# A change to a kernel

A Trainium2 kernel in raw Bass. Each change is traced through the code before it is run; then its result is given, and at the end why.

## The inputs

From the reference program:

~~~python
kernel_name = 'mk_recurrent_d1_jaxref_r8_e8dd9a'
~~~

The reference program's inputs, by name, type and shape:

~~~text
L0_attn_x: float32 [2, 2048, 128]
L0_attn_time_decay: float32 [16, 1]
L0_attn_time_first: float32 [16, 1]
L0_attn_time_mix: float32 [1, 1, 128]
L0_attn_Wk: float32 [128, 128]
L0_attn_Wv: float32 [128, 128]
L0_attn_Wr: float32 [128, 128]
L0_attn_Wo: float32 [128, 128]
L0_ffn_Wg: float32 [128, 8]
L0_ffn_bg: float32 [8]
L0_ffn_W1: float32 [8, 128, 512]
L0_ffn_b1: float32 [8, 512]
L0_ffn_W2: float32 [8, 512, 128]
L0_ffn_b2: float32 [8, 128]
~~~

## The kernel

This version passes the check below. Parts that the changes do not touch are left out, as marked.

~~~python
from contextlib import ExitStack
import concourse.bass as bass
from concourse import mybir
F32 = mybir.dt.float32
BF16 = mybir.dt.bfloat16
F16 = mybir.dt.float16
I32 = mybir.dt.int32
ALU = mybir.AluOpType
ACT = mybir.ActivationFunctionType
AX = mybir.AxisListType
P = 128
BATCH, T = 2, 2048
TOK = BATCH * T
NT = TOK // P
BLK = 512
TPB = BLK // P
NB = TOK // BLK
NBB = NB // BATCH
HEADS = 16
HEAD = P // HEADS
E = 8
HID = 512
HC = HID // P
RING = 8
OUT_RING = 16
HELD = NT
SCATTER_LAG = 5
LAG = 2
POOL_SUMS = (1, 3, 5)
DEEP = LAG + 1
W1_RING = 4
BATCHES = [(0, 1), (1, 2)] + [(n, n + 2) for n in range(2, NT, 2)]
AHEAD = 3
TURN_AT = [0] * NT
for m, (first, end) in enumerate(BATCHES[1:], 1):
    TURN_AT[max(m - 1, first - AHEAD)] = m
BATCH_OF = [m for m, (first, end) in enumerate(BATCHES) for _ in range(first, end)]
SLOTS = NT + E - 1
TURNS = -(-SLOTS // RING)
NS = TURNS * RING
GROUP = 8
SPARE = NS * P
XLOADS = NB
STAT = 6
LN_EPS = 1e-5
K_EPS = 1e-16
K_CLAMP = 60.0
INV_AFTER = 2 * NBB
EARLY = 3 * NBB
LATE = BATCH * 3 * NBB - EARLY
EXP_AFTER = 9
WARM_UP = 46
TAYLOR = 9
SMALL_DECAY = 0.5
ROUND = 12582912.0
HALF_STEP = 127.0 / 256.0
BQ = E * HC
BK = 3 * BQ
class Steps:
    def __init__(self, eng, sem):
        self.eng, self.sem, self.n = eng, sem, 0
    def link(self, ins, meanwhile=None):
        ins.then_inc(self.sem, 1)
        self.n = self.n + 1
        if meanwhile:
            meanwhile()
        self.eng.wait_ge(self.sem, self.n)
class Picks:
    def __init__(self, eng, name, table, top):
        self.eng, self.name, self.table, self.top = eng, name, table, top
        self.regs, self.vals = [], []
    def fetch_for(self, n):
        if n % GROUP or n >= NS:
            return
        m = n // GROUP
        if m >= 2:
            for r in self.regs[m - 2]:
                self.eng.free_register(r)
        regs = [self.eng.alloc_register(f"{self.name}_{n + i}") for i in range(GROUP)]
        self.eng.load(regs, self.table[0:1, n:n + GROUP])
        self.regs.append(regs)
        self.vals += [self.eng.snap(r, donate=True, min_val=0, max_val=self.top) for r in regs]
    def of(self, n):
        return self.vals[n]
def mixture_kernel(nc, x, time_decay, time_first, time_mix, Wk, Wv, Wr, Wo, Wg, bg, W1, b1, W2, b2, out):
    ctx = ExitStack()
    with ctx:
        def sb(name, shape, dt=F32):
            return ctx.enter_context(nc.sbuf_tensor(name, shape, dt))
        def bank(name):
            return ctx.enter_context(nc.psum_tensor(name, [P, BLK], F32))
        def sem(name):
            return ctx.enter_context(nc.semaphore(name))
        xn_rows = nc.dram_tensor("xn_rows", [TOK, P], F32).ap()
        g_rows = nc.dram_tensor("g_rows", [TOK + SPARE, P], F32).ap()
        x_sb = sb("x_sb", [P, NT, P])
        xn_sb = sb("xn_sb", [P, NT, P])
        xnT = sb("xnT", [P, BATCH, T + 1])
# ... lines 99 to 105 left out
        w2 = sb("w2", [P, E * HC, P])
        w2_e = w2[:, :, :].rearrange("p (e c) d -> p e (c d)", c=HC)
        wnat = sb("wnat", [P, 4, P])
        wT = sb("wT", [P, 4, P])
        wg = sb("wg", [P, E])
        wgpad = sb("wgpad", [P, TPB, P + 32])
        bgp = sb("bgp", [P, 1])
        lgT = sb("lgT", [P, BATCH, BLK])
        b1_nat = sb("b1_nat", [BQ, P])
        b2_nat = sb("b2_nat", [BK, P])
        b2_rest = sb("b2_rest", [BK, 2, P])
        b2_part = sb("b2_part", [BK, 3, P], BF16)
        b2_rows = sb("b2_rows", [BK, P], BF16)
# ... lines 119 to 135 left out
        ident = sb("ident", [P, P])
# ... lines 137 to 147 left out
        rstd = sb("rstd", [P, NT])
        newt = sb("newt", [P, NT])
        nbias = sb("nbias", [P, NT])
        lmax = sb("lmax", [P, NT])
        first = sb("first", [P, E])
        wsel = sb("wsel", [P, BATCH, NT // 2, E])
# ... lines 154 to 160 left out
        all_on = sb("all_on", [P, E * NT // 2])
# ... lines 162 to 181 left out
        pad_f = sb("pad_f", [P, NS])
        gidx = sb("gidx", [P, NT], I32)
        sidx = sb("sidx", [P, NS], I32)
        lgT_f = lgT[:, :, :].rearrange("p b t -> p (b t)")
        ecmp, match, rcmp = (lgT_f[:, m * NS * E:m * NS * E + n * E].rearrange("p (n e) -> p n e", e=E)
                             for m, n in enumerate((NS, NS, NT)))
        esum = sb("esum", [P, NS])
        etab = sb("etab", [P, NS], I32)
# ... lines 190 to 203 left out
        psX, psH0, psH1, psT0, psT1, psY, psS, psG = [bank(f"ps{i}") for i in range(8)]
        decay_ps, num = psG[:, 0:1], psG[:, 1:BLK]
        psT = [psT0, psT1]
        psH = [psH0, psH1, psT0]
        psK = [psY, psH0, psH1]
        psL = [psH0, psH1]
        psB = [psG, psS]
        psR, psW = psX, psY
        ld_x = [sem(f"ld_x{j}") for j in range(XLOADS)]
        ld_proj = sem("ld_proj")
        ld_small = sem("ld_small")
        ld_w1 = sem("ld_w1")
        ld_w2 = sem("ld_w2")
        ld_dec = sem("ld_dec")
        ld_bias = sem("ld_bias")
# ... lines 219 to 224 left out
        bias_ready = sem("bias_ready")
# ... lines 226 to 233 left out
        ln_ready = sem("ln_ready")
        xn_pool = sem("xn_pool")
        xn_dve = sem("xn_dve")
        xn_act = sem("xn_act")
        xn_stored = sem("xn_stored")
        xnT_ps = sem("xnT_ps")
        xnT_ready = sem("xnT_ready")
        mixed_a = sem("mixed_a")
        xm_ready = sem("xm_ready")
        wg_ready = sem("wg_ready")
        ld_bg = sem("ld_bg")
        logits_ps = sem("logits_ps")
        lg_ready = sem("lg_ready")
        eps_ready = sem("eps_ready")
        gates = sem("gates")
        oh_ready = sem("oh_ready")
# ... lines 250 to 280 left out
        NCONST = 17
        KVR = [(w, c) for b in range(BATCH) for w in range(3) for c in range(b * NBB, (b + 1) * NBB)]
        AFTER_KVR = {pair: m + 1 for m, pair in enumerate(KVR)}
        bank_of = lambda m: psK[m % 3] if m < EARLY else psS
        Y_BANK = [(psY, psT1)[n % 2] if n < LATE + 2 else (psS, psY, psT1)[n % 3] for n in range(SLOTS)]
        Y_LAST = [max([m for m in range(n) if Y_BANK[m] is Y_BANK[n]], default=-1) for n in range(SLOTS)]
        S_BANK = [psG, psX] + [psH[n % DEEP] for n in range(SLOTS - DEEP, SLOTS)] + Y_BANK[SLOTS - DEEP:]
# ... lines 288 to 291 left out
        every = lambda a, j: a.rearrange("p (q j) -> p j q", j=TPB)[:, j, :]
        HALF = HN = NT // 2
        block = ctx.enter_context(nc.Block())
        @block.sync
        def _(sp):
            for j in range(XLOADS):
                sp.dma_start(x_sb[:, j * TPB:(j + 1) * TPB, :], x_v[:, j, :, :]).then_inc(ld_x[j], 16)
            for t, w in enumerate((Wk, Wv, Wr, Wo)):
                sp.dma_start(wnat[:, t, :], w).then_inc(ld_proj, 16)
            sp.wait_ge(bias_clear, 1)
            for j in range(TPB):
                sp.dma_start(bgp[j * 32:j * 32 + E, :], bg.rearrange("(e o) -> e o", o=1)).then_inc(ld_bg, 16)
            sp.dma_start(b1_nat[:, :], b1.rearrange("e (c h) -> (e c) h", h=P)).then_inc(ld_bias, 16)
            for j in range(3):
                sp.dma_start(b2_nat[j * BQ:j * BQ + E, :], b2).then_inc(ld_bias, 16)
            sp.wait_ge(ld_small, 16 * 2)
            sp.wait_ge(ld_proj, 16 * 4)
            sp.wait_ge(ld_bias, 16 * 4)
            sp.dma_start(w1[:, :, :], W1.rearrange("e d h -> d e h")).then_inc(ld_w1, 16)
            sp.dma_start(w2[:, :, :], W2.rearrange("e (c p) d -> p (e c) d", p=P)).then_inc(ld_w2, 16)
            for b in range(BATCH):
                sp.wait_ge(xn_pool, NBB * (b + 1))
                sp.wait_ge(xn_dve, NBB * (b + 1))
                sp.wait_ge(xn_act, NBB * (b + 1))
                sp.dma_start(xn_v[:, b * NBB:(b + 1) * NBB, :, :],
                             xn_sb[:, b * HALF:(b + 1) * HALF, :].rearrange("p (c j) d -> p c j d", j=TPB)
                             ).then_inc(xn_stored, 16)
            sp.wait_ge(experts_ready, 1)
            sp.wait_ge(ld_w1, 16)
            experts = Picks(sp, "sp_expert", etab, E - 1)
            for n in range(SLOTS):
                experts.fetch_for(n)
                if n >= W1_RING:
                    sp.wait_ge(hid_ps, n - W1_RING + 1)
                sp.dma_start(w1e[n % W1_RING], w1[:, bass.ds(experts.of(n), 1), :].rearrange("p o h -> p (o h)")
                             ).then_inc(w1e_in[n % W1_RING], 16)
            for j in range(OUT_RING):
                sp.wait_ge(scattered[j], 16 * len(range(j, SLOTS, OUT_RING)))
            sp.wait_ge(rw_ready, NB)
            for c in range(NB):
                tiles = slice(c * TPB, (c + 1) * TPB)
                sp.dma_start(g_sb[:, tiles, :], g_v[:, c, :, :]).then_inc(g_loaded[c], 16)
            for c in range(NB):
                if c in POOL_SUMS:
                    sp.wait_ge(out_pool, POOL_SUMS.index(c) + 1)
                else:
                    sp.wait_ge(out_dve, len([m for m in range(c + 1) if m not in POOL_SUMS]))
                sp.dma_start(out_v[:, c, :, :],
                             g_sb[:, c * TPB:(c + 1) * TPB, :]).then_inc(stored, 16)
            sp.wait_ge(stored, 16 * NB)
        @block.gpsimd
        def _(pool):
# ... lines 344 to 347 left out
            step.link(g.memset(ident[:, :], 0.0))
            g.affine_select(out=ident[:, :], in_=ident[:, :], compare_op=ALU.not_equal, fill=1.0, base=0,
                            pattern=[[-1, P]], channel_multiplier=1).then_inc(consts, 1)
            g.memset(bgp[:, :], 0.0)
            g.memset(b2_nat[:, :], 0.0).then_inc(bias_clear, 1)
            step.link(g.memset(wgpad[:, :, :], 0.0))
            step.link(g.memset(before_q[:, :], 0.0))
            g.affine_select(out=before_q[:, :], in_=before_q[:, :], compare_op=ALU.is_gt, fill=-1.0 / P, base=0,
                            pattern=[[1, P]], channel_multiplier=-1).then_inc(consts, 1)
            g.memset(ones_q[:, :], 1.0 / P).then_inc(consts, 1)
            step.link(g.memset(keep[:, :], 1.0))
            g.memset(keep[:, :].rearrange("p (b k) -> p b k", b=BATCH)[:, :, 0], 0.0).then_inc(consts, 1)
            g.memset(all_on[:, :], 1.0).then_inc(consts, 1)
            g.memset(xnT[:, :, 0], 0.0).then_inc(consts, 1)
            for n in range(1, TAYLOR + 1):
                last = g.memset(minus_over_n[:, n - 1:n], -1.0 / n)
            last.then_inc(consts, 1)
            g.iota(first[:, :], pattern=[[-1, E]], base=E, channel_multiplier=0,
                   allow_small_or_imprecise_dtypes=True).then_inc(consts, 1)
            step.link(g.iota(iota_f[:, :], pattern=[[1, P]], base=0, channel_multiplier=0,
                             allow_small_or_imprecise_dtypes=True))
            g.tensor_scalar(iota_q[:, :], iota_f[:, :], -1.0 / P, None, ALU.mult).then_inc(consts, 1)
            step.link(g.iota(iota_s[:, :], pattern=[[1, NS]], base=0, channel_multiplier=0,
                             allow_small_or_imprecise_dtypes=True))
            g.tensor_copy(iota_sh[:, :], iota_s[:, 0:NT]).then_inc(consts, 1)
            g.iota(turn[:, :, :], pattern=[[1, NS], [-1, E - 1]], base=0, channel_multiplier=0,
                   allow_small_or_imprecise_dtypes=True).then_inc(consts, 1)
            g.iota(ranks_e[:, :], pattern=[[-1, E]], base=E - 1, channel_multiplier=0,
                   allow_small_or_imprecise_dtypes=True).then_inc(consts, 1)
            step.link(g.iota(row_at[:, :], pattern=[[P, NT]], base=0, channel_multiplier=1,
                             allow_small_or_imprecise_dtypes=True))
            g.tensor_scalar(row_at[:, :], row_at[:, :], 1.0 / P, None, ALU.mult).then_inc(consts, 1)
            g.memset(rexp[:, :], -1.0).then_inc(consts, 1)
            g.memset(tok1[:, :], 0.0).then_inc(consts, 1)
            step.link(g.iota(tokc[:, :].rearrange("p (c j) -> p c j", j=TPB), pattern=[[BLK, NB], [1, TPB]],
                             base=-TOK // 2, channel_multiplier=TPB,
                             allow_small_or_imprecise_dtypes=True))
            g.tensor_copy(tokc_h[:, :, :], tokc[:, :].unsqueeze(2).to_broadcast([P, NT, 2])).then_inc(consts, 1)
            g.iota(padrow[:, :], pattern=[[P, NS]], base=TOK + 1, channel_multiplier=1,
                   allow_small_or_imprecise_dtypes=True).then_inc(consts, 1)
            g.memset(zk[:, :], 0.0).then_inc(consts, 1)
            pool.wait_ge(ld_small, 16 * 2)
            g.tensor_copy(wgpad[:, :, 0:E], wg[:, :].unsqueeze(1).to_broadcast([P, TPB, E])).then_inc(wg_ready, 1)
            pool.wait_ge(dec_ready, 1)
            step.link(g.tensor_scalar(ydec[:, :], dec[:, :], SMALL_DECAY, None, ALU.min))
            g.tensor_scalar(small[:, :], dec[:, :], SMALL_DECAY, None, ALU.is_le)
# ... lines 394 to 398 left out
            g.tensor_tensor(ser[:, :], ser[:, :], small[:, :], ALU.mult)
            step.link(g.tensor_tensor(a_exp[:, :], a_exp[:, :], large[:, :], ALU.mult))
            g.tensor_tensor(a[:, :], a_exp[:, :], ser[:, :], ALU.add).then_inc(decay_ready, 1)
            for k in range(NB):
                if k % NBB == 0:
                    pool.wait_ge(ln_ready, k // NBB + 1)
                for j in range(2):
                    n = k * TPB + j
                    last = g.tensor_scalar(xn_sb[:, n, :], x_sb[:, n, :], rstd[:, n:n + 1], nbias[:, n:n + 1],
                                           ALU.mult, ALU.add)
                last.then_inc(xn_pool, 1)
            def gather(s):
                j = s % RING
                if s >= RING:
                    pool.wait_ge(xgT_ps, BATCH_OF[s - RING] + 1)
                g.indirect_dma_start(xg[j][:, :], None, xn_rows,
                                     bass.IndirectOffsetOnAxis(gidx[:, s:s + 1], 0)).then_inc(gathered[j], 16)
            def scatter(s):
                j = s % OUT_RING
                pool.wait_ge(g_ready, s + 1)
                g.indirect_dma_start(g_rows, bass.IndirectOffsetOnAxis(sidx[:, s:s + 1], 0), gout[j][:, :],
                                     None).then_inc(scattered[j], 16)
            pool.wait_ge(gidx_ready, 1)
            pool.wait_ge(xn_stored, 16 * BATCH)
            for s in range(RING):
                gather(s)
            pool.wait_ge(idx_ready, 1)
            for s in range(SLOTS + SCATTER_LAG):
                if s + RING < NT:
# ... lines 428 to 430 left out
            for c in POOL_SUMS:
                cols = slice(c * TPB, (c + 1) * TPB)
                pool.wait_ge(prod_ready, c + 1)
                g.tensor_tensor(g_sb[:, cols, :], g_sb[:, cols, :], x_sb[:, cols, :], ALU.add).then_inc(out_pool, 1)
        @block.vector
        def _(dve):
# ... lines 437 to 439 left out
            def stats_tile():
                n = with_stats[0]
                with_stats[0] += 1
                if n % (NT // XLOADS) == 0:
                    dve.wait_ge(ld_x[n // (NT // XLOADS)], 16)
                return v.bn_stats(stats[:, n, :], x_sb[:, n, :])
            def finish_stats(h, go_on):
                t = slice(h * HALF, (h + 1) * HALF)
                v.tensor_tensor(msum[:, t], stats[:, t, 1], stats[:, t, 4], ALU.add)
                step.link(v.tensor_tensor(mdif[:, t], stats[:, t, 1], stats[:, t, 4], ALU.subtract))
                v.tensor_tensor(var[:, t], stats[:, t, 2], stats[:, t, 5], ALU.add)
                step.link(v.scalar_tensor_tensor(out=newt[:, t], in0=mdif[:, t], scalar=0.25, in1=mdif[:, t],
                                                 op0=ALU.mult, op1=ALU.mult), go_on)
                v.scalar_tensor_tensor(out=var[:, t], in0=var[:, t], scalar=1.0 / P, in1=newt[:, t],
                                       op0=ALU.mult, op1=ALU.add).then_inc(var_ready, 1)
                go_on()
                go_on()
                dve.wait_ge(var_ready, h + 1)
                dve.wait_ge(std_ready, h + 1)
                step.link(v.reciprocal(rstd[:, t], std[:, t]), go_on)
                step.link(v.tensor_tensor(newt[:, t], rstd[:, t], rstd[:, t], ALU.mult), go_on)
                step.link(v.scalar_tensor_tensor(out=newt[:, t], in0=var[:, t], scalar=LN_EPS, in1=newt[:, t],
                                                 op0=ALU.add, op1=ALU.mult), go_on)
                step.link(v.tensor_scalar(newt[:, t], newt[:, t], -0.5, 1.5, ALU.mult, ALU.add), go_on)
                step.link(v.tensor_tensor(rstd[:, t], rstd[:, t], newt[:, t], ALU.mult), go_on)
                v.scalar_tensor_tensor(out=nbias[:, t], in0=msum[:, t], scalar=-0.5, in1=rstd[:, t],
                                       op0=ALU.mult, op1=ALU.mult).then_inc(ln_ready, 1)
                go_on()
                dve.wait_ge(ln_ready, h + 1)
            own_tiles = [n for n in range(NT) if n % TPB == 3]
            def normalise_tile():
                n = own_tiles[normalised[0]]
                normalised[0] += 1
                v.tensor_scalar(xn_sb[:, n, :], x_sb[:, n, :], rstd[:, n:n + 1], nbias[:, n:n + 1],
                                ALU.mult, ALU.add).then_inc(xn_dve, 1)
            def normalise_first_half():
                if normalised[0] < len(own_tiles) // 2:
                    normalise_tile()
            def mix_shifted(k):
                dve.wait_ge(mixed_a, k + 1)
                b, c = divmod(k, NBB)
                if c:
                    dve.wait_ge(xnT_ready, k + 1)
                v.scalar_tensor_tensor(out=xmT[:, k * BLK:(k + 1) * BLK], in0=xnT[:, b, c * BLK:(c + 1) * BLK],
                                       scalar=omt[:, 0:1], in1=xmT[:, k * BLK:(k + 1) * BLK],
                                       op0=ALU.mult, op1=ALU.add).then_inc(xm_ready, 1)
            while with_stats[0] < HALF - TPB:
                stats_tile()
            dve.wait_ge(ld_small, 16 * 2)
            v.tensor_scalar(omt[:, :], tmix[:, :], -1.0, 1.0, ALU.mult, ALU.add).then_inc(omt_ready, 1)
            while with_stats[0] < HALF:
                last = stats_tile()
            step.link(last)
            finish_stats(0, go_on=stats_tile)
            for _ in range(len(own_tiles) // 4):
                normalise_tile()
            while with_stats[0] < NT:
                last = stats_tile()
            step.link(last)
            finish_stats(1, go_on=normalise_first_half)
            while normalised[0] < len(own_tiles):
                normalise_tile()
            def pick_experts(h):
                t = slice(h * HN, (h + 1) * HN)
                logit = psB[h][:, :].rearrange("p (i j c) -> p j i c", i=TPB, j=NBB)[:, :, :, 0:E]
                grid = lambda a: a.rearrange("p (j i) -> p j i", i=TPB).unsqueeze(3).to_broadcast([P, NBB, TPB, E])
                dve.wait_ge(gates, h + 1)
                step.link(v.tensor_reduce(lmax[:, t].rearrange("p (j i) -> p j i", i=TPB), logit, AX.X, ALU.max))
                step.link(v.tensor_tensor(wsel[:, h, :, :].rearrange("p (j i) e -> p j i e", i=TPB), logit,
                                          grid(lmax[:, t]), ALU.is_equal))
                step.link(v.tensor_tensor(wsel[:, h, :, :], wsel[:, h, :, :],
                                          first[:, :].unsqueeze(1).to_broadcast([P, HN, E]), ALU.mult))
                step.link(v.tensor_reduce(wmax[:, t], wsel[:, h, :, :], AX.X, ALU.max))
                step.link(v.tensor_tensor(oh[:, h, :, :].rearrange("p e n -> p n e"), wsel[:, h, :, :],
                                          wmax[:, t].unsqueeze(2).to_broadcast([P, HN, E]), ALU.is_equal))
                v.tensor_tensor_scan(cum[:, h, :, :].rearrange("p e n -> p (e n)"),
                                     all_on[:, :],
                                     oh[:, h, :, :].rearrange("p e n -> p (e n)"), 0.0,
                                     ALU.mult, ALU.add).then_inc(oh_ready, 1)
# ... lines 519 to 533 left out
            def rows_onehot(n0, n1):
                shape = [P, n1 - n0, P // 2, 2]
                return v.tensor_tensor(grid_of(ohlo[:, n0:n1, :]), pairs(iota_q[:, :]).to_broadcast(shape),
                                       lo_h[:, n0:n1, :].unsqueeze(2).to_broadcast(shape), ALU.is_equal)
            def split_bias():
                dve.wait_ge(ld_bias, 16 * 4)
                step.link(v.tensor_copy(b2_part[:, 0, :], b2_nat[:, :]))
                step.link(v.tensor_tensor(b2_rest[:, 0, :], b2_nat[:, :], b2_part[:, 0, :], ALU.subtract))
                step.link(v.tensor_copy(b2_part[:, 1, :], b2_rest[:, 0, :]))
                step.link(v.tensor_tensor(b2_rest[:, 1, :], b2_rest[:, 0, :], b2_part[:, 1, :], ALU.subtract))
                step.link(v.tensor_copy(b2_part[:, 2, :], b2_rest[:, 1, :]))
                for j in range(3):
                    rows = slice(j * BQ, (j + 1) * BQ)
                    last = v.tensor_copy(b2_rows[rows, :], b2_part[rows, j, :])
                last.then_inc(bias_ready, 1)
            dve.wait_ge(omt_ready, 1)
            mix_shifted(0)
            mix_shifted(1)
            split_bias()
            pick_experts(0)
            mix_shifted(2)
            mix_shifted(3)
# ... lines 556 to 561 left out
            v.tensor_tensor(grid_of(ohhi), grid_of(is_hi), tokc_h[:, :, :].unsqueeze(2).to_broadcast(shape), ALU.mult)
            rows_onehot(0, HN).then_inc(onehots, 1)
            rows_onehot(HN, HN + HN // 2).then_inc(onehots, 1)
            rows_onehot(HN + HN // 2, NT).then_inc(onehots, 1)
            def diagonal(a):
                return bass.AP(a, 0, [[NS + E - 1, P], [1, NS], [1, E]])
            def cap_keys(b):
                here = slice(b * T, (b + 1) * T)
                dve.wait_ge(kvr_out, AFTER_KVR[0, (b + 1) * NBB - 1])
                v.tensor_scalar(kT[:, here], kT[:, here], K_CLAMP, None, ALU.min).then_inc(k_capped, 1)
            v.tensor_copy(ends[:, :], psR[:, NT * E:NT * E + E])
            step.link(v.tensor_scalar(ends_in[:, :], psR[:, NT * E:NT * E + E], NT - 0.5, None, ALU.min))
# ... lines 574 to 576 left out
            inv = psG[:, 0:NT]
            v.tensor_scalar(gidx[:, :], inv, float(TOK // 2), None, ALU.add).then_inc(gidx_ready, 1)
            dve.wait_ge(turns_ready, 1)
            step.link(v.tensor_reduce(esum[:, :], ecmp[:, :, 0:E - 1], AX.X, ALU.add))
            v.tensor_copy(etab[:, :], esum[:, :]).then_inc(experts_ready, 1)
            v.tensor_tensor(ttab[:, :], iota_s[:, :], esum[:, :], ALU.subtract).then_inc(held_ready, 1)
            v.tensor_scalar(tok1[:, E - 1:E - 1 + NT], inv, float(TOK // 2 + 1), None, ALU.add)
            step.link(v.tensor_tensor(rcmp[:, :, :], row_at[:, :].unsqueeze(2).to_broadcast([P, NT, E]),
# ... lines 585 to 598 left out
            def attend(q):
# ... lines 600 to 621 left out
                dve.wait_ge(dve_step, n0 + SCAN_K)
                v.tensor_tensor(den[:, :], kef[:, here], zk[:, 0:BLK], ALU.add).then_inc(dve_step, 1)
                dve.wait_ge(dve_step, n0 + SCAN_KV)
                v.scalar_tensor_tensor(out=now, in0=num[:, BLK - 2:BLK - 1], scalar=a[:, 0:1], in1=vT[:, c1 - 1:c1],
# ... lines 626 to 631 left out
                v.scalar_tensor_tensor(out=num, in0=vT[:, c0 + 1:c1], scalar=ef[:, 0:1],
                                       in1=num, op0=ALU.mult, op1=ALU.add).then_inc(dve_step, 1)
                v.reciprocal(rden[:, 0:BLK // 2], den[:, 0:BLK // 2]).then_inc(dve_step, 1)
                dve.wait_ge(dve_step, n0 + NUM)
                v.scalar_tensor_tensor(out=num, in0=rT[:, c0 + 1:c1], scalar=1.0, in1=num,
# ... lines 637 to 669 left out
        def _(act):
            s = nc.scalar
            act.dma_start(tdec[:, :], time_decay.to_broadcast([HEADS, HEAD])).then_inc(ld_dec, 16)
            act.dma_start(tfir[:, :], time_first.to_broadcast([HEADS, HEAD])).then_inc(ld_dec, 16)
            act.dma_start(tmix[:, :], time_mix.rearrange("a b d -> d (a b)")).then_inc(ld_small, 16)
            act.dma_start(wg[:, :], Wg).then_inc(ld_small, 16)
            def deviation(h):
                t = slice(h * HALF, (h + 1) * HALF)
                act.wait_ge(var_ready, h + 1)
                s.activation(std[:, t], var[:, t], ACT.Sqrt, bias=eps[:, 0:1]).then_inc(std_ready, 1)
            act.wait_ge(consts, 1)
            for j in range(3):
                rows = slice(j * BQ, (j + 1) * BQ)
                s.copy(sel[rows, :, :], ident[rows, j * BQ:j * BQ + E].unsqueeze(2).to_broadcast([BQ, E, P])
                       ).then_inc(sel_ready, 1)
            act.wait_ge(ld_dec, 16 * 2)
            s.activation(dec[:, :], tdec[:, :], ACT.Exp).then_inc(act_step, 1)
            s.activation(ef[:, :], tfir[:, :], ACT.Exp).then_inc(act_step, 1)
            act.wait_ge(act_step, 1)
            s.activation(a_exp[:, :], dec[:, :], ACT.Exp, scale=-1.0).then_inc(dec_ready, 1)
            def normalise(k):
                n = k * TPB + 2
                act.wait_ge(ln_ready, k // NBB + 1)
                s.activation(xn_sb[:, n, :], x_sb[:, n, :], ACT.Identity, bias=nbias[:, n:n + 1],
                             scale=rstd[:, n:n + 1]).then_inc(xn_act, 1)
            def copy_xnT(k):
                b, c = divmod(k, NBB)
                act.wait_ge(xnT_ps, k + 1)
                s.copy(xnT[:, b, 1 + c * BLK:1 + (c + 1) * BLK], psT[k % 2][:, :]).then_inc(xnT_ready, 1)
            def mix_here(k):
                b, c = divmod(k, NBB)
                act.wait_ge(xnT_ready, k + 1)
                s.mul(xmT[:, k * BLK:(k + 1) * BLK], xnT[:, b, 1 + c * BLK:1 + (c + 1) * BLK],
                      tmix[:, 0:1]).then_inc(mixed_a, 1)
            def copy_logits(h):
                act.wait_ge(logits_ps, h + 1)
                s.activation(lgT[:, h, :], psL[h][:, :], ACT.Identity, bias=bgp[:, 0:1]).then_inc(lg_ready, 1)
            act.wait_ge(eps_ready, 1)
            s.activation(sqrt_eps[:, :], eps[:, :], ACT.Sqrt)
            deviation(0)
            for k in range(NBB):
                normalise(k)
            copy_xnT(0)
            deviation(1)
            copy_xnT(1)
            act.wait_ge(ld_small, 16 * 2)
            mix_here(0)
            copy_xnT(2)
            mix_here(1)
            copy_xnT(3)
            for k in range(NBB, NB):
                normalise(k)
            act.wait_ge(ld_bg, 16 * TPB)
            copy_logits(0)
            copy_xnT(4)
            mix_here(2)
            copy_xnT(5)
            copy_xnT(6)
            mix_here(3)
            copy_xnT(7)
            mix_here(4)
            copy_logits(1)
            act.wait_ge(wT_ps, 1)
            s.copy(wT[:, :, :].rearrange("p t d -> p (t d)"), psW[:, :]).then_inc(wT_ready, 1)
            act.wait_ge(b1T_ps, 1)
            s.copy(b1T[:, :], psT1[:, 0:BQ]).then_inc(b1T_ready, 1)
            def exp_k(q):
                here = slice(q * BLK, (q + 1) * BLK)
                act.wait_ge(k_capped, q // NBB + 1)
                s.activation(kT[:, here], kT[:, here], ACT.Exp).then_inc(k_ready, 1)
            experts = Picks(act, "act_expert", etab, E - 1)
            def copy_xgT(m):
                first, end = BATCHES[m]
                act.wait_ge(xgT_ps, m + 1)
                s.copy(xgT[:, first % HELD:first % HELD + end - first, :].rearrange("p n t -> p (n t)"),
                       psX[:, 0:(end - first) * P]).then_inc(layer1_in, 1)
            def relu(n):
                act.wait_ge(hid_ps, n + 1)
                for c in range(HC):
                    cols = slice(c * P, (c + 1) * P)
                    last = s.activation(hidT[n % DEEP][:, cols], psH[n % DEEP][:, cols], ACT.Relu,
                                        bias=b1T_e[:, bass.ds(experts.of(n), 1), c:c + 1].rearrange("p o c -> p (o c)"))
                last.then_inc(hid_ready, 1)
            def copy_y(n):
                act.wait_ge(y_ps, n + 1)
                if n >= OUT_RING:
                    act.wait_ge(scattered[n % OUT_RING], 16 * (n // OUT_RING))
                s.copy(gout[n % OUT_RING][:, :], Y_BANK[n][:, 0:P]).then_inc(g_ready, 1)
            def copy_kvr(m):
                t, c = KVR[m]
                here = slice(c * BLK, (c + 1) * BLK)
                act.wait_ge(kvr_ps, m + 1)
                ps = bank_of(m)
                if t < 2:
                    s.copy((kT, vT)[t][:, here], ps[:, :]).then_inc(kvr_out, 1)
                else:
                    s.activation(rT[:, here], ps[:, :], ACT.Tanh, scale=0.5).then_inc(kvr_out, 1)
            for m in range(INV_AFTER):
                copy_kvr(m)
# ... lines 769 to 776 left out
            exp_k(1)
            act.wait_ge(experts_ready, 1)
            act.wait_ge(b1T_ready, 1)
            act.wait_ge(inv_ps, 1)
            act.wait_ge(xn_stored, 16 * BATCH)
            experts.fetch_for(0)
            for n in range(SLOTS):
# ... lines 784 to 800 left out
            for c in range(NB):
                cols = slice(c * TPB, (c + 1) * TPB)
                act.wait_ge(g_loaded[c], 16)
                s.activation(g_sb[:, cols, :], g_sb[:, cols, :], ACT.Silu).then_inc(gated, 1)
        @block.tensor
        def _(pe):
# ... lines 807 to 809 left out
                t.matmul(psS[:, :], ones[:, :], ones[:, 0:1].to_broadcast([P, BLK]), start=True, stop=True)
            pe.wait_ge(consts, NCONST)
            def transposes(k):
                pe.wait_ge(xn_pool, k + 1)
                pe.wait_ge(xn_act, k + 1)
                pe.wait_ge(xn_dve, k + 1)
                if k >= 2:
                    pe.wait_ge(xnT_ready, k - 1)
                for j in range(TPB):
                    last = t.transpose(every(psT[k % 2][:, :], j), xn_sb[:, k * TPB + j, :], ident[:, :])
                last.then_inc(xnT_ps, 1)
            def logits(k):
                h, j = divmod(k, NBB)
                if k == 0:
                    pe.wait_ge(wg_ready, 1)
                pe.wait_ge(xnT_ready, k + 1)
                last = t.matmul(psL[h][:, :], wgpad[:, :, :].rearrange("p j c -> p (j c)")[:, j * P:(j + 1) * P],
                                xnT[:, h, 1 + j * BLK:1 + (j + 1) * BLK], start=j == 0, stop=j == NBB - 1)
                if j == NBB - 1:
                    last.then_inc(logits_ps, 1)
            def logits_by_token(h):
                pe.wait_ge(lg_ready, h + 1)
                for i in range(TPB):
                    last = t.transpose(psB[h][:, i * P:(i + 1) * P], every(lgT[:, h, :], i), ident[:, :])
                last.then_inc(gates, 1)
            def ranks():
                EN = E * NT // 2
                flat = lambda a: a[:, h, :, :].rearrange("p e n -> p (e n)")
                upto = lambda b, e0, e1: cum[:, b, e0:e1, NT // 2 - 1]
                pe.wait_ge(oh_ready, 2)
                for h in range(BATCH):
                    here = psR[:, h * EN:(h + 1) * EN]
                    t.matmul(here, ones_q[:, :], flat(cum), start=True, stop=False)
                    t.matmul(here, before_q[:, :], flat(oh), start=False, stop=False)
                    if h:
                        t.matmul(here, ones_q[:, :], upto(0, 0, E).unsqueeze(2).to_broadcast([P, E, NT // 2]),
                                 start=False, stop=True)
                    else:
                        t.matmul(psR[:, NT // 2:EN], ones_q[:, :],
                                 upto(1, 0, E - 1).unsqueeze(2).to_broadcast([P, E - 1, NT // 2]),
                                 start=False, stop=True)
                t.matmul(psR[:, 2 * EN:2 * EN + E], ones_q[:, :], upto(0, 0, E), start=True, stop=False)
                last = t.matmul(psR[:, 2 * EN:2 * EN + E], ones_q[:, :], upto(1, 0, E), start=False, stop=True)
                last.then_inc(rank_ps, 1)
            def kvr(m):
                w, c = KVR[m]
                if m > EARLY:
                    pe.wait_ge(kvr_out, m)
                elif 3 <= m < EARLY:
                    pe.wait_ge(kvr_out, m - 2)
                pe.wait_ge(xm_ready, c + 1)
                last = t.matmul(bank_of(m)[:, :], wT[:, w, :], xmT[:, c * BLK:(c + 1) * BLK], start=True, stop=True)
                last.then_inc(kvr_ps, 1)
# ... lines 863 to 868 left out
            logits(2)
            logits(3)
            transposes(4)
            logits_by_token(0)
            transposes(5)
            logits(4)
            transposes(6)
# ... lines 876 to 880 left out
            for m in range(4):
                last = t.transpose(psW[:, m * P:(m + 1) * P], wnat[:, m, :], ident[:, :])
            last.then_inc(wT_ps, 1)
            logits_by_token(1)
            pe.wait_ge(xnT_ready, NB)
            pe.wait_ge(ld_bias, 16 * 4)
            t.transpose(psT1[:, 0:BQ], b1_nat[:, :], ident[0:BQ, 0:BQ]).then_inc(b1T_ps, 1)
            pe.wait_ge(wT_ready, 1)
            for m in range(3):
# ... lines 890 to 898 left out
            def transpose_rows(m):
                first, end = BATCHES[m]
                if m:
                    pe.wait_ge(layer1_in, m)
                for n in range(first, end):
                    pe.wait_ge(gathered[n % RING], 16 * (n // RING + 1))
                    last = t.transpose(psX[:, (n - first) * P:(n - first + 1) * P], xg[n % RING][:, :], ident[:, :])
                last.then_inc(xgT_ps, 1)
            def layer1(n):
                pe.wait_ge(layer1_in, BATCH_OF[min(n, NT - 1)] + 1)
                pe.wait_ge(w1e_in[n % W1_RING], 16 * (n // W1_RING + 1))
                for c in range(HC):
                    cols = slice(c * P, (c + 1) * P)
                    last = t.matmul(psH[n % DEEP][:, cols], w1e[n % W1_RING][:, cols],
                                    xgT[:, bass.ds(held.of(n), 1), :].rearrange("p o t -> p (o t)"),
                                    start=True, stop=True)
                last.then_inc(hid_ps, 1)
# ... lines 916 to 930 left out
            def project(q):
                pe.wait_ge(rw_ready, q + 1)
                if q == 0:
                    pe.wait_ge(rw_ready, NB)
                elif q == 1:
                    pe.wait_ge(layer1_in, len(BATCHES))
                elif q > NB - 1 - DEEP:
                    pe.wait_ge(g_ready, SLOTS - NB + q + 1)
                for j in range(TPB):
                    last = t.matmul(S_BANK[q][:, j * P:(j + 1) * P], every(rw[q], j), wT[:, 3, :],
                                    start=True, stop=True)
                last.then_inc(s_ps, 1)
# ... lines 943 to 947 left out
            pe.wait_ge(experts_ready, 1)
            pe.wait_ge(bias_ready, 1)
            pe.wait_ge(sel_ready, 3)
            pe.wait_ge(ld_w2, 16)
            experts.fetch_for(0)
            pe.wait_ge(held_ready, 1)
# ... lines 954 to 974 left out
_INS = ['L0_attn_x', 'L0_attn_time_decay', 'L0_attn_time_first', 'L0_attn_time_mix', 'L0_attn_Wk', 'L0_attn_Wv',
        'L0_attn_Wr', 'L0_attn_Wo', 'L0_ffn_Wg', 'L0_ffn_bg', 'L0_ffn_W1', 'L0_ffn_b1', 'L0_ffn_W2', 'L0_ffn_b2']
def kernel(**inputs):
# ... lines 978 to 983 left out
    for name in _INS:
        arr = _np.ascontiguousarray(inputs[name])
        arrays[f"in_{name}"] = arr
        args.append(nc.dram_tensor(f"in_{name}", arr.shape, _mybir.dt.from_np(arr.dtype), kind="ExternalInput").ap())
    args.append(nc.dram_tensor("out_x", (BATCH, T, P), F32, kind="ExternalOutput").ap())
# ... lines 989 to 992 left out
~~~

## The check

Each version is built for the chip and then run in the instruction-level simulator with its race detector on. The run must end, and the outputs must be finite and agree with the reference within bounds. A version can fail by a data race, a semaphore race, a deadlock, NaN or inf, wrong values, a read of memory that it has not written, or a refusal by the build. The simulator fills memory that was never written with NaN and refuses most reads of bytes that still belong to an earlier tile.

## Change 1, to the kernel above

~~~diff
--- before.py
+++ after.py
@@ -51,11 +51,16 @@
 EXP_AFTER = 9
 WARM_UP = 46
 TAYLOR = 9
+POOL_TILES = [(0, 1)] * NBB + [(0,)] * NBB
+DVE_TILES = [(3,)] * 2 + [()] * 2 + [(1, 3)] * NBB
+ACT_TILES = [(2,)] * 2 + [(2, 3)] * 2 + [(2,)] * NBB
 SMALL_DECAY = 0.5
 ROUND = 12582912.0
 HALF_STEP = 127.0 / 256.0
 BQ = E * HC
 BK = 3 * BQ
+def tiles_upto(tiles, k):
+    return sum(len(tiles[m]) for m in range(k + 1))
 class Steps:
     def __init__(self, eng, sem):
         self.eng, self.sem, self.n = eng, sem, 0
@@ -108,9 +113,8 @@
         wnat = sb("wnat", [P, 4, P])
         wT = sb("wT", [P, 4, P])
         wg = sb("wg", [P, E])
-        wgpad = sb("wgpad", [P, TPB, P + 32])
-        bgp = sb("bgp", [P, 1])
-        lgT = sb("lgT", [P, BATCH, BLK])
+        bg_row = sb("bg_row", [1, E])
+        tabs = sb("tabs", [P, BATCH * BLK])
         b1_nat = sb("b1_nat", [BQ, P])
         b2_nat = sb("b2_nat", [BK, P])
         b2_rest = sb("b2_rest", [BK, 2, P])
@@ -182,8 +186,7 @@
         pad_f = sb("pad_f", [P, NS])
         gidx = sb("gidx", [P, NT], I32)
         sidx = sb("sidx", [P, NS], I32)
-        lgT_f = lgT[:, :, :].rearrange("p b t -> p (b t)")
-        ecmp, match, rcmp = (lgT_f[:, m * NS * E:m * NS * E + n * E].rearrange("p (n e) -> p n e", e=E)
+        ecmp, match, rcmp = (tabs[:, m * NS * E:m * NS * E + n * E].rearrange("p (n e) -> p n e", e=E)
                              for m, n in enumerate((NS, NS, NT)))
         esum = sb("esum", [P, NS])
         etab = sb("etab", [P, NS], I32)
@@ -206,7 +209,6 @@
         psT = [psT0, psT1]
         psH = [psH0, psH1, psT0]
         psK = [psY, psH0, psH1]
-        psL = [psH0, psH1]
         psB = [psG, psS]
         psR, psW = psX, psY
         ld_x = [sem(f"ld_x{j}") for j in range(XLOADS)]
@@ -240,10 +242,7 @@
         xnT_ready = sem("xnT_ready")
         mixed_a = sem("mixed_a")
         xm_ready = sem("xm_ready")
-        wg_ready = sem("wg_ready")
         ld_bg = sem("ld_bg")
-        logits_ps = sem("logits_ps")
-        lg_ready = sem("lg_ready")
         eps_ready = sem("eps_ready")
         gates = sem("gates")
         oh_ready = sem("oh_ready")
@@ -299,8 +298,7 @@
             for t, w in enumerate((Wk, Wv, Wr, Wo)):
                 sp.dma_start(wnat[:, t, :], w).then_inc(ld_proj, 16)
             sp.wait_ge(bias_clear, 1)
-            for j in range(TPB):
-                sp.dma_start(bgp[j * 32:j * 32 + E, :], bg.rearrange("(e o) -> e o", o=1)).then_inc(ld_bg, 16)
+            sp.dma_start(bg_row[:, :], bg.rearrange("(o e) -> o e", o=1)).then_inc(ld_bg, 16)
             sp.dma_start(b1_nat[:, :], b1.rearrange("e (c h) -> (e c) h", h=P)).then_inc(ld_bias, 16)
             for j in range(3):
                 sp.dma_start(b2_nat[j * BQ:j * BQ + E, :], b2).then_inc(ld_bias, 16)
@@ -308,14 +306,14 @@
             sp.wait_ge(ld_proj, 16 * 4)
             sp.wait_ge(ld_bias, 16 * 4)
             sp.dma_start(w1[:, :, :], W1.rearrange("e d h -> d e h")).then_inc(ld_w1, 16)
-            sp.dma_start(w2[:, :, :], W2.rearrange("e (c p) d -> p (e c) d", p=P)).then_inc(ld_w2, 16)
             for b in range(BATCH):
-                sp.wait_ge(xn_pool, NBB * (b + 1))
-                sp.wait_ge(xn_dve, NBB * (b + 1))
-                sp.wait_ge(xn_act, NBB * (b + 1))
+                sp.wait_ge(xn_pool, tiles_upto(POOL_TILES, (b + 1) * NBB - 1))
+                sp.wait_ge(xn_dve, tiles_upto(DVE_TILES, (b + 1) * NBB - 1))
+                sp.wait_ge(xn_act, tiles_upto(ACT_TILES, (b + 1) * NBB - 1))
                 sp.dma_start(xn_v[:, b * NBB:(b + 1) * NBB, :, :],
                              xn_sb[:, b * HALF:(b + 1) * HALF, :].rearrange("p (c j) d -> p c j d", j=TPB)
                              ).then_inc(xn_stored, 16)
+            sp.dma_start(w2[:, :, :], W2.rearrange("e (c p) d -> p (e c) d", p=P)).then_inc(ld_w2, 16)
             sp.wait_ge(experts_ready, 1)
             sp.wait_ge(ld_w1, 16)
             experts = Picks(sp, "sp_expert", etab, E - 1)
@@ -348,9 +346,7 @@
             step.link(g.memset(ident[:, :], 0.0))
             g.affine_select(out=ident[:, :], in_=ident[:, :], compare_op=ALU.not_equal, fill=1.0, base=0,
                             pattern=[[-1, P]], channel_multiplier=1).then_inc(consts, 1)
-            g.memset(bgp[:, :], 0.0)
             g.memset(b2_nat[:, :], 0.0).then_inc(bias_clear, 1)
-            step.link(g.memset(wgpad[:, :, :], 0.0))
             step.link(g.memset(before_q[:, :], 0.0))
             g.affine_select(out=before_q[:, :], in_=before_q[:, :], compare_op=ALU.is_gt, fill=-1.0 / P, base=0,
                             pattern=[[1, P]], channel_multiplier=-1).then_inc(consts, 1)
@@ -386,8 +382,13 @@
             g.iota(padrow[:, :], pattern=[[P, NS]], base=TOK + 1, channel_multiplier=1,
                    allow_small_or_imprecise_dtypes=True).then_inc(consts, 1)
             g.memset(zk[:, :], 0.0).then_inc(consts, 1)
-            pool.wait_ge(ld_small, 16 * 2)
-            g.tensor_copy(wgpad[:, :, 0:E], wg[:, :].unsqueeze(1).to_broadcast([P, TPB, E])).then_inc(wg_ready, 1)
+            for k in range(NB):
+                if k % NBB == 0:
+                    pool.wait_ge(ln_ready, k // NBB + 1)
+                for j in POOL_TILES[k]:
+                    n = k * TPB + j
+                    g.tensor_scalar(xn_sb[:, n, :], x_sb[:, n, :], rstd[:, n:n + 1], nbias[:, n:n + 1],
+                                    ALU.mult, ALU.add).then_inc(xn_pool, 1)
             pool.wait_ge(dec_ready, 1)
             step.link(g.tensor_scalar(ydec[:, :], dec[:, :], SMALL_DECAY, None, ALU.min))
             g.tensor_scalar(small[:, :], dec[:, :], SMALL_DECAY, None, ALU.is_le)
@@ -399,14 +400,16 @@
             g.tensor_tensor(ser[:, :], ser[:, :], small[:, :], ALU.mult)
             step.link(g.tensor_tensor(a_exp[:, :], a_exp[:, :], large[:, :], ALU.mult))
             g.tensor_tensor(a[:, :], a_exp[:, :], ser[:, :], ALU.add).then_inc(decay_ready, 1)
-            for k in range(NB):
-                if k % NBB == 0:
-                    pool.wait_ge(ln_ready, k // NBB + 1)
-                for j in range(2):
-                    n = k * TPB + j
-                    last = g.tensor_scalar(xn_sb[:, n, :], x_sb[:, n, :], rstd[:, n:n + 1], nbias[:, n:n + 1],
-                                           ALU.mult, ALU.add)
-                last.then_inc(xn_pool, 1)
+            pool.wait_ge(ld_bias, 16 * 4)
+            step.link(g.tensor_copy(b2_part[:, 0, :], b2_nat[:, :]))
+            step.link(g.tensor_tensor(b2_rest[:, 0, :], b2_nat[:, :], b2_part[:, 0, :], ALU.subtract))
+            step.link(g.tensor_copy(b2_part[:, 1, :], b2_rest[:, 0, :]))
+            step.link(g.tensor_tensor(b2_rest[:, 1, :], b2_rest[:, 0, :], b2_part[:, 1, :], ALU.subtract))
+            step.link(g.tensor_copy(b2_part[:, 2, :], b2_rest[:, 1, :]))
+            for j in range(3):
+                rows = slice(j * BQ, (j + 1) * BQ)
+                last = g.tensor_copy(b2_rows[rows, :], b2_part[rows, j, :])
+            last.then_inc(bias_ready, 1)
             def gather(s):
                 j = s % RING
                 if s >= RING:
@@ -466,15 +469,13 @@
                                        op0=ALU.mult, op1=ALU.mult).then_inc(ln_ready, 1)
                 go_on()
                 dve.wait_ge(ln_ready, h + 1)
-            own_tiles = [n for n in range(NT) if n % TPB == 3]
+            own_tiles = [k * TPB + j for k in range(NB) for j in DVE_TILES[k]]
+            in_first = tiles_upto(DVE_TILES, NBB - 1)
             def normalise_tile():
                 n = own_tiles[normalised[0]]
                 normalised[0] += 1
                 v.tensor_scalar(xn_sb[:, n, :], x_sb[:, n, :], rstd[:, n:n + 1], nbias[:, n:n + 1],
                                 ALU.mult, ALU.add).then_inc(xn_dve, 1)
-            def normalise_first_half():
-                if normalised[0] < len(own_tiles) // 2:
-                    normalise_tile()
             def mix_shifted(k):
                 dve.wait_ge(mixed_a, k + 1)
                 b, c = divmod(k, NBB)
@@ -491,22 +492,21 @@
                 last = stats_tile()
             step.link(last)
             finish_stats(0, go_on=stats_tile)
-            for _ in range(len(own_tiles) // 4):
+            for _ in range(in_first):
                 normalise_tile()
             while with_stats[0] < NT:
                 last = stats_tile()
             step.link(last)
-            finish_stats(1, go_on=normalise_first_half)
+            finish_stats(1, go_on=lambda: None)
             while normalised[0] < len(own_tiles):
                 normalise_tile()
             def pick_experts(h):
                 t = slice(h * HN, (h + 1) * HN)
-                logit = psB[h][:, :].rearrange("p (i j c) -> p j i c", i=TPB, j=NBB)[:, :, :, 0:E]
-                grid = lambda a: a.rearrange("p (j i) -> p j i", i=TPB).unsqueeze(3).to_broadcast([P, NBB, TPB, E])
+                logit = psB[h][:, 0:HN * E].rearrange("p (n e) -> p n e", e=E)
                 dve.wait_ge(gates, h + 1)
-                step.link(v.tensor_reduce(lmax[:, t].rearrange("p (j i) -> p j i", i=TPB), logit, AX.X, ALU.max))
-                step.link(v.tensor_tensor(wsel[:, h, :, :].rearrange("p (j i) e -> p j i e", i=TPB), logit,
-                                          grid(lmax[:, t]), ALU.is_equal))
+                step.link(v.tensor_reduce(lmax[:, t], logit, AX.X, ALU.max))
+                step.link(v.tensor_tensor(wsel[:, h, :, :], logit, lmax[:, t].unsqueeze(2).to_broadcast([P, HN, E]),
+                                          ALU.is_equal))
                 step.link(v.tensor_tensor(wsel[:, h, :, :], wsel[:, h, :, :],
                                           first[:, :].unsqueeze(1).to_broadcast([P, HN, E]), ALU.mult))
                 step.link(v.tensor_reduce(wmax[:, t], wsel[:, h, :, :], AX.X, ALU.max))
@@ -535,21 +535,9 @@
                 shape = [P, n1 - n0, P // 2, 2]
                 return v.tensor_tensor(grid_of(ohlo[:, n0:n1, :]), pairs(iota_q[:, :]).to_broadcast(shape),
                                        lo_h[:, n0:n1, :].unsqueeze(2).to_broadcast(shape), ALU.is_equal)
-            def split_bias():
-                dve.wait_ge(ld_bias, 16 * 4)
-                step.link(v.tensor_copy(b2_part[:, 0, :], b2_nat[:, :]))
-                step.link(v.tensor_tensor(b2_rest[:, 0, :], b2_nat[:, :], b2_part[:, 0, :], ALU.subtract))
-                step.link(v.tensor_copy(b2_part[:, 1, :], b2_rest[:, 0, :]))
-                step.link(v.tensor_tensor(b2_rest[:, 1, :], b2_rest[:, 0, :], b2_part[:, 1, :], ALU.subtract))
-                step.link(v.tensor_copy(b2_part[:, 2, :], b2_rest[:, 1, :]))
-                for j in range(3):
-                    rows = slice(j * BQ, (j + 1) * BQ)
-                    last = v.tensor_copy(b2_rows[rows, :], b2_part[rows, j, :])
-                last.then_inc(bias_ready, 1)
             dve.wait_ge(omt_ready, 1)
             mix_shifted(0)
             mix_shifted(1)
-            split_bias()
             pick_experts(0)
             mix_shifted(2)
             mix_shifted(3)
@@ -688,10 +676,11 @@
             act.wait_ge(act_step, 1)
             s.activation(a_exp[:, :], dec[:, :], ACT.Exp, scale=-1.0).then_inc(dec_ready, 1)
             def normalise(k):
-                n = k * TPB + 2
                 act.wait_ge(ln_ready, k // NBB + 1)
-                s.activation(xn_sb[:, n, :], x_sb[:, n, :], ACT.Identity, bias=nbias[:, n:n + 1],
-                             scale=rstd[:, n:n + 1]).then_inc(xn_act, 1)
+                for j in ACT_TILES[k]:
+                    n = k * TPB + j
+                    s.activation(xn_sb[:, n, :], x_sb[:, n, :], ACT.Identity, bias=nbias[:, n:n + 1],
+                                 scale=rstd[:, n:n + 1]).then_inc(xn_act, 1)
             def copy_xnT(k):
                 b, c = divmod(k, NBB)
                 act.wait_ge(xnT_ps, k + 1)
@@ -701,34 +690,30 @@
                 act.wait_ge(xnT_ready, k + 1)
                 s.mul(xmT[:, k * BLK:(k + 1) * BLK], xnT[:, b, 1 + c * BLK:1 + (c + 1) * BLK],
                       tmix[:, 0:1]).then_inc(mixed_a, 1)
-            def copy_logits(h):
-                act.wait_ge(logits_ps, h + 1)
-                s.activation(lgT[:, h, :], psL[h][:, :], ACT.Identity, bias=bgp[:, 0:1]).then_inc(lg_ready, 1)
             act.wait_ge(eps_ready, 1)
             s.activation(sqrt_eps[:, :], eps[:, :], ACT.Sqrt)
             deviation(0)
             for k in range(NBB):
                 normalise(k)
+            deviation(1)
             copy_xnT(0)
-            deviation(1)
             copy_xnT(1)
+            normalise(4)
+            normalise(5)
+            copy_xnT(2)
+            normalise(6)
+            normalise(7)
+            copy_xnT(3)
             act.wait_ge(ld_small, 16 * 2)
             mix_here(0)
-            copy_xnT(2)
             mix_here(1)
-            copy_xnT(3)
-            for k in range(NBB, NB):
-                normalise(k)
-            act.wait_ge(ld_bg, 16 * TPB)
-            copy_logits(0)
             copy_xnT(4)
+            copy_xnT(5)
             mix_here(2)
-            copy_xnT(5)
             copy_xnT(6)
+            copy_xnT(7)
             mix_here(3)
-            copy_xnT(7)
             mix_here(4)
-            copy_logits(1)
             act.wait_ge(wT_ps, 1)
             s.copy(wT[:, :, :].rearrange("p t d -> p (t d)"), psW[:, :]).then_inc(wT_ready, 1)
             act.wait_ge(b1T_ps, 1)
@@ -810,9 +795,9 @@
                 t.matmul(psS[:, :], ones[:, :], ones[:, 0:1].to_broadcast([P, BLK]), start=True, stop=True)
             pe.wait_ge(consts, NCONST)
             def transposes(k):
-                pe.wait_ge(xn_pool, k + 1)
-                pe.wait_ge(xn_act, k + 1)
-                pe.wait_ge(xn_dve, k + 1)
+                pe.wait_ge(xn_pool, tiles_upto(POOL_TILES, k))
+                pe.wait_ge(xn_act, tiles_upto(ACT_TILES, k))
+                pe.wait_ge(xn_dve, tiles_upto(DVE_TILES, k))
                 if k >= 2:
                     pe.wait_ge(xnT_ready, k - 1)
                 for j in range(TPB):
@@ -820,18 +805,18 @@
                 last.then_inc(xnT_ps, 1)
             def logits(k):
                 h, j = divmod(k, NBB)
-                if k == 0:
-                    pe.wait_ge(wg_ready, 1)
+                if j == 0:
+                    pe.wait_ge(ld_small, 16 * 2)
+                    pe.wait_ge(ld_bg, 16)
+                    t.matmul(psB[h][:, 0:HN * E], all_on[0:1, 0:P],
+                             bg_row[:, :].unsqueeze(1).to_broadcast([1, HN, E]), start=True, stop=False)
                 pe.wait_ge(xnT_ready, k + 1)
-                last = t.matmul(psL[h][:, :], wgpad[:, :, :].rearrange("p j c -> p (j c)")[:, j * P:(j + 1) * P],
-                                xnT[:, h, 1 + j * BLK:1 + (j + 1) * BLK], start=j == 0, stop=j == NBB - 1)
+                for i in range(TPB):
+                    n = j * TPB + i
+                    last = t.matmul(psB[h][:, n * E:(n + 1) * E], every(xnT[:, h, 1 + j * BLK:1 + (j + 1) * BLK], i),
+                                    wg[:, :], start=False, stop=n == HN - 1)
                 if j == NBB - 1:
-                    last.then_inc(logits_ps, 1)
-            def logits_by_token(h):
-                pe.wait_ge(lg_ready, h + 1)
-                for i in range(TPB):
-                    last = t.transpose(psB[h][:, i * P:(i + 1) * P], every(lgT[:, h, :], i), ident[:, :])
-                last.then_inc(gates, 1)
+                    last.then_inc(gates, 1)
             def ranks():
                 EN = E * NT // 2
                 flat = lambda a: a[:, h, :, :].rearrange("p e n -> p (e n)")
@@ -869,7 +854,6 @@
             logits(2)
             logits(3)
             transposes(4)
-            logits_by_token(0)
             transposes(5)
             logits(4)
             transposes(6)
@@ -881,7 +865,6 @@
             for m in range(4):
                 last = t.transpose(psW[:, m * P:(m + 1) * P], wnat[:, m, :], ident[:, :])
             last.then_inc(wT_ps, 1)
-            logits_by_token(1)
             pe.wait_ge(xnT_ready, NB)
             pe.wait_ge(ld_bias, 16 * 4)
             t.transpose(psT1[:, 0:BQ], b1_nat[:, :], ident[0:BQ, 0:BQ]).then_inc(b1T_ps, 1)
~~~

### Trace

1. Hunks in order:
 - New tables POOL_TILES, DVE_TILES, ACT_TILES and helper `tiles_upto`.
 - `wgpad`, `bgp`, `lgT` go; `bg_row` [1,8] and `tabs` [P,1024] come; `ecmp/match/rcmp` view `tabs`.
 - `psL` and semaphores `wg_ready`, `logits_ps`, `lg_ready` go.
 - SP: one load of `bg_row` on `ld_bg`; the `w2` load moves behind the `xn_rows` stores; new counts on `xn_pool/xn_dve/xn_act`.
 - Pool: `bgp` and `wgpad` memsets and the `wgpad` copy go; normalising moves before the decay work, with an increment per tile; the bias split arrives.
 - DVE: new `own_tiles`, `finish_stats(1)` without filler, `pick_experts` reads `psB[h][:, 0:128]`, `split_bias` gone.
 - ACT: `normalise` loops over ACT_TILES, `copy_logits` gone, order changed.
 - PE: `transposes` waits recomputed; `logits` writes `psB` (psG, psS) directly and increments `gates`; `logits_by_token` gone.

2. Tile coverage. Blocks 0 and 1: Pool 0,1; ACT 2; DVE 3. Blocks 2 and 3: Pool 0,1; ACT 2,3; DVE none. Blocks 4 to 7: Pool 0; DVE 1,3; ACT 2. Every block has each j exactly once, so no tile of `xn_sb` is skipped or written twice.

3. Do the counts match the issue order? Running totals for k=0..7: Pool 2,4,6,8,9,10,11,12; ACT 1,2,4,6,7,8,9,10; DVE 1,2,2,2,4,6,8,10. DVE's `own_tiles` is [3,7,17,19,21,23,25,27,29,31], ascending by block, so count 4 means 3,7,17,19 are done. `in_first` is 2 and `while normalised[0] < len(own_tiles)` drains the other eight. ACT calls 0 to 3, then 4,5,6,7, in order. Each semaphore has one incrementing engine, and each of those queues is strict FIFO. The SP store waits are 8/2/6 and 12/10/10, the full half and the full set. Counts close.

4. Early Pool normalising: can it block something it needs? It waits `ln_ready` 1 and 2. These need DVE statistics and ACT `deviation`, which needs `consts` 1 (the `ident` select, earlier), `ld_dec`, `act_step`, `eps_ready`. The producer of `eps_ready` is in left-out lines, which the diff does not alter. `dec_ready` comes from ACT before `deviation(0)`. No printed line on the way to `ln_ready` 2 waits for `decay_ready` or `bias_ready`. No cycle.

5. ACT order. `deviation(1)` now precedes `copy_xnT(0)` and waits `var_ready` 2. DVE reaches that after `finish_stats(0)`, two tiles and the remaining statistics, none waiting on a copy. `normalise(4)` waits `ln_ready` 2, which needs `std_ready` 2, already issued. PE `transposes(2)` waits `xnT_ready` 1 and `transposes(3)` waits 2: copies 0 and 1 come first on ACT. `logits(3)` waits 4, met by `copy_xnT(3)`, which needs `transposes(3)`. Then `transposes(4)` waits 3, `transposes(5)` waits 4, `logits(4)` waits 5, `transposes(6)` waits 5, while ACT runs copies 4, 5, mix 2, copies 6, 7. The mixes wait only for `xnT_ready`. The calls in lines 863 to 868 and 876 to 880 are left out and their order is unchanged. No deadlock shows.

6. Statistics on DVE. With an empty `go_on`, are the dependent small operations still separated? `link` attaches an increment and waits on it whatever `meanwhile` does, and `var` and `nbias` have `wait_ge(var_ready, h + 1)` and `wait_ge(ln_ready, h + 1)`. The fillers carried no needed order.

7. Bias matmul. `all_on[0:1, 0:P]`: `all_on` is [P, 8*32/2] = [P,128], so the slice fits. It is lhsT [1,128]; rhs is [1,16,8] with step 0 on the middle dim; out is `psB[h][:, 0:128]`, 512 bytes in one bank. K=1 on both sides, both starting at partition 0. Writers: Pool memset `all_on` is the fifth `consts` increment and PE waits `consts` 17; `bg_row` comes by one DMA, and PE waits `ld_bg` 16, the full increment. The printed Pool lines give 18 `consts` increments against NCONST 17; the eighteenth is `zk`, which these matmuls do not read, and none of the first seventeen was removed.

8. Accumulation. The Trainium skill's PSUM page says a first matmul clears bits over the bank in the written quadrants, and later ones add where the bit is set. The start matmul covers 128 partitions and columns 0..127, leaving those bits set. The sixteen following matmuls use `start=False` on columns n*8..n*8+7: n=0 writes 0..7, n=7 writes 56..63, n=15 writes 120..127 and has `stop`. Could another start clear the bank midway? Transposes go to psT0 and psT1; group 1 is in psS, group 0 in psG. The warm-up on psS precedes the psS group on the same in-order PE. Each group is clean in the printed lines.

9. Operands of the token matmuls. lhsT `every(xnT[:, h, 1 + j*512 : ...], i)` is [128,128] with step 4; the last column is 1+2048 = 2049, the width of `xnT`. rhs `wg` is [128,8], guarded by `ld_small` 32, covering both loads. Output partition q is token j*512+4q+i, tile n=4j+i. The old read took `p j i c` of columns i*128+j*32+c, the same (j,i) order. The new flat `(n e)` view agrees, and `lmax[:, t]` is [P,16] against [P,16,8].

10. Bank sharing. DVE reads psG after `gates` 1, carried by the last matmul of `logits(3)`; the tensor engine page says matmuls complete in program order. PE then fills psS, another bank. DVE reads psS after `gates` 2; printed `kvr` uses psS only for m >= 12. `ranks` waits `oh_ready` 2, after both reads. Printed reuse of psG (`inv`, `num`) belongs to later phases; some of their PE writers are left out, with relations to `oh_ready` unchanged. Removing the psL use only frees psH0 and psH1.

11. Waits lost with removed blocks. Pool no longer waits `ld_small`, but reads `wg` no more; ACT waits `ld_small` before `mix_here(0)`, DVE before `omt`. Column 0 of `xnT` reaches `mix_shifted(0)` by consts, PE, `xnT_ready`, `mixed_a`. `first` and `all_on` reach DVE through `gates`.

12. Bias split on Pool. All operands are SBUF, in the last three copies with starts 0, 32, 64, widths 32, and each dependent step is linked. `ld_bias` 64 covers b1 and three b2 loads; padding rows come from the memset before `bias_clear`. Does `bias_ready` on the last of three copies cover the others, which use other cores? The GPSIMD page says completion needs all eight cores, and each core takes instructions in order, so the earlier shares are finished. PE waits `bias_ready` 1.

13. `tabs` holds 2*320+256 = 896 of 1024 columns. Net SBUF shrinks by about 2.5 KiB. The `w2` load moved later now also waits on normalising, and PE waits `ld_w2` before using it.

14. Nothing found fails. The riskiest new access is the sub-column accumulation in psG/psS over the bias seed, closed by `start=True` on all 128 columns from the same PE queue and by `gates` on the final matmul. The forecast is a pass, with remaining doubt in left-out lines.

Verdict before the run: it passes the check (chance of passing: 87 in 100).

### Result

The version failed with a data race.

~~~text
RaceCondition: Serialization hazard (Pool instruction with Q7 core 0 reading SBUF partitions 32-47 then Pool instruction with Q7 core 2 reading SBUF partitions 32-47): the earlier instruction is Pool instruction #76 and engine Pool is only synchronized with Pool instructions through #74 when the current instruction issues; two Q7 cores both reading, or both writing, the same 16 SBUF partitions at the same time can corrupt data and hang the Pool engine (seen on trn2 hardware). Make the Pool engine wait for the earlier instruction's completion before it issues the current one.
Earlier instruction:
I-544 :  PL TensorCopy out=[dt.bfloat16@b2_rows_set+4096:[[128, 32], [1, 128]]] in=[dt.bfloat16@b2_part_set+12416:[[384, 32], [1, 128]]] 
Current instruction:
I-550 :  PL DMACopy out=[dt.float32@xg0_set:[[128, 128], [1, 128]]] in=[dt.float32@xn_rows_set:[[128, 4096], [1, 128]], dt.int32@gidx_set:[[32, 128], [1, 1]], R[Pool_last_index_548]] queue=qPoolDynamic mode=Copy oob_is_err=True cce_op=AluOpType.bypass single_packet=False ant_dge_precooked=False  update:S[gathered0]+=16
~~~

## Trying a fix

The message pairs Pool instruction #76, the `b2_rows` copy for `j = 1` (its input offset 12416 is 32*384 + 128), with the first gather, `gather(0)`, which reads `gidx`. Q7 cores count from an operand's start partition. The copy starts at 32, so core 0 reads partitions 32-47; `gidx` starts at 0, so core 2 reads them. Synchronization through #74 fits the last `step.link`; the three copies are then #75 to #77. `last.then_inc(bias_ready, 1)` signals PE, but Pool never waits on it. `gidx_ready` and `xn_stored` do not order these copies. Moving the split onto Pool set this off. Step 12 considered only completion. Pool must wait for #77, which also covers the `j = 2` copy at 64. Waiting right after the increment protects whatever Pool issues next. The other printed Pool compute operands start at partition 0.

~~~diff
--- before.py
+++ after.py
@@ -411,4 +411,5 @@
                 last = g.tensor_copy(b2_rows[rows, :], b2_part[rows, j, :])
             last.then_inc(bias_ready, 1)
+            pool.wait_ge(bias_ready, 1)
             def gather(s):
                 j = s % RING
~~~

The wait makes all three copies complete before any gather is issued, so no differently numbered core can read their partitions at the same time. The increment is already issued and stays at one, so PE's `bias_ready` wait is unchanged and no cycle arises. The three copies touch disjoint partitions. The remaining risk is a second fault hidden by this early stop, such as logit accumulation over the bias or expert choice changing through rounding. Chance of passing: 85 in 100.

The patched version passed the check.

The pass confirms that a Pool wait on `bias_ready` closes the reported hazard and that nothing else fails the check; the patched version was not run on a chip. It cures the fault: the `j = 1` and `j = 2` copies both finish before a gather. It gives up overlap between the last copies and what Pool does next. "Step 12 considered only completion" is false: it also listed "starts 0, 32, 64, widths 32" and the links.

## Why change 1 failed

The rule comes from the message, with the fact that a Pool compute instruction counts its Q7 cores from the operand's start partition. Two different cores may not both read, or both write, the same 16 SBUF partitions at the same time, so Pool must be synchronized with the earlier instruction's completion before it issues the later one.

Before the change the split ran on `v`. Pool's last printed compute before the gathers was normalising, with start partition 0 and covered by `xn_stored`.

The hazard is real on trn2, so a chip could be harmed too. Whether the two accesses would actually overlap there was not run.

The trace in hindsight. Step 12 went wrong. It noted "starts 0, 32, 64, widths 32", then asked only whether `bias_ready` covers the three copies for PE. It assumed Pool's own next instructions needed nothing. Its remark that the other copies "use other cores" is also false: counted from starts 0, 32 and 64, each copy of 32 partitions runs on Q7 cores 0 and 1. Its conclusion that the last increment covers all three copies still holds. The printed code has only the `gidx_ready` and `xn_stored` waits between the copies and the first `gather(s)`. Setting the core map of the second copy beside the 128-partition index operand would have shown the overlap.

Step 11 listed waits lost with removed blocks, but no step checked what the moved block's last copies leave pending before Pool's DMAs.

To carry over. When work moves onto Pool with operands starting at a partition other than 0, map the Q7 cores from each start and compare them with the Pool instructions before and after, index-reading DMAs included. Where different cores both read, or both write, the same 16 partitions, look for a Pool wait that follows the earlier instruction's completion. It may come through another engine, as `xn_stored` does for the normalising, but a wait by another engine alone does not hold Pool back.
